# A change to a kernel

A Trainium2 kernel in raw Bass for eight cores. Each change is traced through the code before it is run; then its result is given, and at the end why.

## The inputs

From the reference program:

~~~python
kernel_name = 'mk_decoder_preln_d2_seqx_r4_1bd807'
~~~

The reference program's inputs, by name, type and shape, before any split over the cores:

~~~text
x: float32 [8, 256, 256]
ctx_1024: float32 [8, 77, 256]
mask_1x1xSxS2_fk1: float32 [1, 1, 256, 77]
L0_attn_w_qkv: float32 [768, 256]
L0_attn_b_qkv: float32 [768]
L0_attn_qn_w: float32 [16]
L0_attn_kn_w: float32 [16]
L0_attn_w_proj: float32 [256, 256]
L0_attn_b_proj: float32 [256]
L0_xattn_Wq: float32 [256, 256]
L0_xattn_Wk: float32 [256, 256]
L0_xattn_Wv: float32 [256, 256]
L0_xattn_gq: float32 [16]
L0_xattn_bq: float32 [16]
L0_xattn_gk: float32 [16]
L0_xattn_bk: float32 [16]
L0_xattn_Wo: float32 [256, 256]
L0_xattn_bo: float32 [256]
L0_ffn_centroids: float32 [16, 256]
L0_ffn_expert_biases: float32 [16]
L0_ffn_Wr: float32 [16, 256, 256]
L0_ffn_br: float32 [16, 256]
L0_ffn_Ws: float32 [2, 256, 256]
L0_ffn_bs: float32 [2, 256]
L1_attn_Wq: float32 [256, 256]
L1_attn_bq: float32 [256]
L1_attn_Wk: float32 [256, 256]
L1_attn_bk: float32 [256]
L1_attn_Wv: float32 [256, 256]
L1_attn_bv: float32 [256]
L1_attn_Wo: float32 [256, 256]
L1_attn_bo: float32 [256]
L1_attn_head_mask: float32 [16]
L1_xattn_wq_w: float32 [256, 256]
L1_xattn_wq_b: float32 [256]
L1_xattn_wk_w: float32 [256, 256]
L1_xattn_wk_b: float32 [256]
L1_xattn_wv_w: float32 [256, 256]
L1_xattn_wv_b: float32 [256]
L1_xattn_dense_w: float32 [256, 256]
L1_xattn_dense_b: float32 [256]
L1_ffn_sim_matrix: float32 [256, 8]
L1_ffn_gates: float32 [8]
L1_ffn_q_proj: float32 [8, 256, 128]
L1_ffn_k_proj: float32 [8, 256, 128]
L1_ffn_v_proj: float32 [8, 256, 128]
L1_ffn_o_proj: float32 [8, 128, 256]
~~~

## The kernel

This version passes the check below. Parts that the changes do not touch are left out, as marked.

~~~python
import numpy as np
from contextlib import ExitStack
import concourse.bass as bass
from concourse import mybir
fp32 = mybir.dt.float32
fp32r = mybir.dt.float32r
bf16 = mybir.dt.bfloat16
ALU = mybir.AluOpType
ACT = mybir.ActivationFunctionType
AX = mybir.AxisListType
CORES = 8
S, C = 256, 256
SK = 77
H, DH = 16, 16
P = 128
T = S // P
# ... lines 17 to 22 left out
N_ROUTED, N_ATTN = 16, 8
# ... lines 24 to 33 left out
    engine.nop(nofuse=True)
# ... lines 35 to 41 left out
class Norm:
# ... lines 43 to 69 left out
    def centre_parts(self, dve, bank, t):
        nc, shared = self.nc, self.shared
        nc.vector.scalar_tensor_tensor(shared.xc[:, t], bank[:, 0:C], bank[:, C:C + 1], shared.xc[:, t], ALU.add, ALU.add).then_inc(shared.xc_done, 1)
    def add_x(self, dve, t):
        x = self.shared.x
        self.nc.vector.tensor_tensor(x[:, t, :], self.parts[t][:, 0:C], x[:, t, :], ALU.add).then_inc(self.x_added, 1)
    def wait_added(self, engine, t):
        engine.wait_ge(self.x_added, t + 1)
    def scale(self, pool):
        nc, shared = self.nc, self.shared
        for t in range(T):
            n = self.tiles + t + 1
            pool.wait_ge(shared.moments_done, n)
            nc.gpsimd.tensor_scalar(shared.var_eps[:, t:t + 1], shared.mean_var[:, t, 1:2], LN_EPS, None, ALU.add).then_inc(shared.var_eps_done, 1)
# ... lines 84 to 86 left out
    def scale_quickly(self, act, t):
# ... lines 88 to 91 left out
        nc.scalar.activation(shared.rstd[:, t:t + 1], shared.var_eps[:, t:t + 1], ACT.Exp, scale=-0.5).then_inc(shared.rstd_done, 1)
# ... lines 93 to 97 left out
    def transposed(self, act, bank, t):
        act.wait_ge(self.shared.xc_t_in_psum, self.tiles + t + 1)
        self.nc.scalar.activation(self.shared.xc_t[:, :, tile(t)], bank, ACT.Copy).then_inc(self.shared.xc_t_done, 1)
# ... lines 101 to 116 left out
def maxima_until(n):
    return MAXIMA_ORDER.index(n) + 1
def self_attention(nc, shared, name, norm, following, wqkv, wo, wait_weights, wait_late, wait_values, columns=None, values_bias=None, biases=None,
# ... lines 120 to 122 left out
    with ExitStack() as ctx:
        def sb(n, shape, dt=fp32):
            return ctx.enter_context(nc.sbuf_tensor(f"{name}_{n}", shape, dt))
        def ps(n, shape, dt=fp32):
            return ctx.enter_context(nc.psum_tensor(f"{name}_{n}", shape, dt))
        def signal(n):
            shared.signals.append(nc.alloc_semaphore(f"{name}_{n}"))
            return shared.signals[-1]
# ... lines 131 to 203 left out
        def sync(sp):
            if opening:
                opening.sync(sp)
            if start_others:
                start_others(sp)
        def gpsimd(pool):
            if opening:
                opening.gpsimd(pool)
                norm.scale(pool)
# ... lines 213 to 224 left out
            if not normed:
                wait_values(pool)
                pool.wait_ge(v_copied, 1)
                nc.gpsimd.tensor_tensor(v[:, :, :, 0:DH], v[:, :, :, 0:DH],
                                        values_bias.rearrange("p (h d) -> p h d", d=DH).unsqueeze(1).broadcast_to([P, T, H, DH]), ALU.add).then_inc(v_done, 1)
# ... lines 230 to 232 left out
        def tensor(pe):
# ... lines 234 to 257 left out
            def wait_max_place(n):
                if n in BEFORE_IN_PLACE:
                    pe.wait_ge(max_done, maxima_until(BEFORE_IN_PLACE[n]))
                elif n == 0 and normed:
                    wait_copied(pe)
                elif n <= 1:
                    norm.wait_transposed(pe, T - 1)
                elif n == 4:
                    pe.wait_ge(q_t_done, 1)
                elif n == 5:
# ... lines 268 to 274 left out
            def wait_scores(heads_of):
                for n in heads_of:
# ... lines 277 to 279 left out
                    elif n < 13:
# ... lines 281 to 324 left out
            def weigh(g):
# ... lines 326 to 328 left out
                elif g < G - 1:
# ... lines 330 to 411 left out
        def scalar(act):
# ... lines 413 to 415 left out
            def head_rms(t):
                act.wait_ge(ms_done, t + 1)
                nc.scalar.activation(head_ln[:, t, :], head_ms[:, t, :], ACT.Ln, bias=shared.rms_eps[:, :], scale=1.0 / DH)\
                    .then_inc(ln_ms_done, 1)
                act.wait_ge(ln_ms_done, t + 1)
                nc.scalar.activation(head_rs[:, t, :], head_ln[:, t, :], ACT.Exp, scale=-0.5).then_inc(head_rs_done, 1)
            def copy_q(m):
                if normed:
                    act.wait_ge(q_t_in_psum, CT * (T - 1) + m + 1)
                    nc.scalar.activation(q_t[:, m, :], q_t_bank[m], ACT.Copy).then_inc(q_t_done, 1)
# ... lines 426 to 428 left out
            def copy_keys(e):
                if normed:
                    act.wait_ge(k_t_in_psum, CT * T)
                    act.wait_ge(key_gain_done, 1)
                    nc.scalar.activation(k_t[e][:, 1, :], k_t_bank[1], ACT.Copy, scale=key_gain[:, e:e + 1]).then_inc(k_t_done[1], 1)
                else:
                    act.wait_ge(k_t_in_psum, CT)
                    nc.scalar.activation(k_t[e][:, 1, :], k_t_bank[1], ACT.Identity, bias=columns[:, 1, 1 + e:2 + e],
                                         scale=shared.parity[:, e:e + 1]).then_inc(k_t_done[1], 1)
            def copy_values():
                act.wait_ge(v_in_psum, T)
                act.wait_ge(v_ones_done, 1)
                nc.scalar.activation(v[:, :, :, 0:DH], v_bank[:, :, :].rearrange("p t (h d) -> p t h d", d=DH), ACT.Copy).then_inc(v_copied, 1)
            def copy_max_rows(g):
                act.wait_ge(max_rows_in_psum, g + 1)
                nc.scalar.activation(max_rows[:, g, :], max_rows_bank, ACT.Copy).then_inc(max_rows_done, 1)
            def exponentials(n):
                act.wait_ge(scores_in_psum[n % HG], n // HG + 1)
                nc.scalar.activation(probs[:, n], score_place[n][:, :, :], ACT.Exp, scale=SCALE).then_inc(probs_done, 1)
            def reciprocal(g):
# ... lines 449 to 451 left out
                nc.scalar.activation(den[:, g], log_den[:, g], ACT.Exp, scale=-1.0).then_inc(recip_done, 1)
# ... lines 453 to 500 left out
        def vector(dve):
            def projected(t):
                dve.wait_ge(qk_in_psum, t + 1)
                norm.wait_scaled(dve, t)
                nc.vector.scalar_tensor_tensor(qk[:, t], qk_bank[t][:, :, :], rstd[:, t:t + 1], biases[:, 0:2 * C].rearrange("p (a c) -> p a c", a=2),
                                               ALU.mult, ALU.add).then_inc(qk_done, 1)
            def mean_squares(t):
                dve.wait_ge(sq_done, t + 1)
                nc.vector.tensor_reduce(head_ms[:, t, :], qk_sq[:, t].rearrange("p (h d) -> p h d", d=DH), AX.X, ALU.add)\
# ... lines 510 to 515 left out
            def values(t):
                dve.wait_ge(v_in_psum, T)
                dve.wait_ge(v_ones_done, 1)
                nc.vector.scalar_tensor_tensor(v[:, t, :, 0:DH], v_bank[:, t, :].rearrange("p (h d) -> p h d", d=DH), rstd[:, t:t + 1],
                                               biases[:, 2 * C:3 * C].rearrange("p (h d) -> p h d", d=DH), ALU.mult, ALU.add).then_inc(v_done, 1)
            def copy_keys(e):
# ... lines 522 to 525 left out
                else:
                    dve.wait_ge(k_t_in_psum, 1)
                    nc.vector.tensor_scalar(k_t[e][:, 0, :], k_t_bank[0], shared.parity[:, e:e + 1], columns[:, 0, 1 + e:2 + e],
                                            ALU.mult, ALU.add).then_inc(k_t_done[0], 1)
# ... lines 530 to 603 left out
def negative_means(nc, dve, wo, sums, sums_done, means_done):
    nc.vector.tensor_reduce(sums[:, :], wo[:, :, 0:C], AX.X, ALU.add).then_inc(sums_done, 1)
    dve.wait_ge(sums_done, 1)
    nc.vector.tensor_scalar(wo[:, :, C], sums[:, :], -1.0 / C, None, ALU.mult).then_inc(means_done, 1)
def finish_layer(nc, dve, x, out_bank, out_in_psum, x_done, following):
# ... lines 609 to 613 left out
    for t in range(T):
        dve.wait_ge(out_in_psum, t + 1)
        nc.vector.tensor_tensor(x[:, t, :], out_bank[t][:, 0:C], x[:, t, :], ALU.add).then_inc(x_done, 1)
# ... lines 617 to 620 left out
class NormedContextKeys:
    def __init__(self, nc, shared, name, wkv, wq, wait, wait_wq, gain, offset):
        self.wait, self.wait_wq = wait, wait_wq
# ... lines 624 to 633 left out
    def copy(self, act, bank):
        act.wait_ge(self.in_psum, 1)
        self.nc.scalar.activation(self.shared.ctx_kv[0:SK, :], bank[0:SK, :], ACT.Copy).then_inc(self.copied, 1)
    def prepare(self, pool):
# ... lines 638 to 649 left out
        def sum_heads(out, src, n):
            halves = shared.ctx_halves[0:n, 0:src.shape[1], :]
            half = DH // 2
            step(ops.tensor_tensor(halves, src[:, :, 0:half], src[:, :, half:DH], ALU.add))
            while half > 2:
                half //= 2
                step(ops.tensor_tensor(halves[:, :, 0:half], halves[:, :, 0:half], halves[:, :, half:2 * half], ALU.add))
            step(ops.tensor_tensor(out, halves[:, :, 0], halves[:, :, 1], ALU.add))
# ... lines 658 to 667 left out
        step(ops.tensor_scalar(sums, sums, 1.0 / DH, LN_EPS, ALU.mult, ALU.add))
# ... lines 669 to 682 left out
    def copy_keys(self, act, bank):
        act.wait_ge(self.k_t_in_psum, 1)
        for e in range(2):
            self.nc.scalar.activation(self.k_t[:, e, :, :], bank, ACT.Identity, bias=self.offset[:, e:e + 1], scale=self.gain[:, e:e + 1])\
# ... lines 687 to 691 left out
class ContextKeys:
    def __init__(self, nc, shared, name, wkv, wait, columns, values_bias):
        self.nc, self.shared, self.wkv, self.wait, self.columns, self.values_bias = nc, shared, wkv, wait, columns, values_bias
# ... lines 695 to 708 left out
    def copy(self, dve, bank):
        dve.wait_ge(self.in_psum, 1)
        for m in range(CT):
            for e in range(2):
                self.nc.vector.tensor_scalar(self.k_t[:, e, m, :], bank[:, m * SK:(m + 1) * SK], self.shared.parity[:, e:e + 1],
                                             self.columns[:, m, 1 + e:2 + e], ALU.mult, ALU.add).then_inc(self.copied, 1)
# ... lines 715 to 718 left out
def cross_attention(nc, shared, name, norm, following, keys, wq, wo, wait_late, columns, mask=None, at_start=None, at_end=None, w_split=None, router=None, attention_weights=None,
# ... lines 720 to 723 left out
    with ExitStack() as ctx:
        def sb(n, shape, dt=fp32):
            return ctx.enter_context(nc.sbuf_tensor(f"{name}_{n}", shape, dt))
        def ps(n, shape, dt=fp32):
            return ctx.enter_context(nc.psum_tensor(f"{name}_{n}", shape, dt))
        def signal(n):
            shared.signals.append(nc.alloc_semaphore(f"{name}_{n}"))
            return shared.signals[-1]
# ... lines 732 to 793 left out
        def shift(engine, g):
            flat = "p t h s -> p (t h) s"
            return engine.tensor_tensor(shifted[:, g].rearrange(flat), masked_scores[:, g].rearrange(flat),
                                        neg_max[:, g].rearrange("p t h -> p (t h)").unsqueeze(2).broadcast_to([P, T * HG, SK]), ALU.add)
        def sync(sp):
            pass
        def gpsimd(pool):
# ... lines 801 to 811 left out
            else:
                norm.scale(pool)
# ... lines 814 to 945 left out
        def scalar(act):
            def square(t):
                act.wait_ge(q_in_psum, t + 1)
                norm.wait_scaled(act, t)
                nc.scalar.activation(q_sq[:, t, :], q_bank[t][:, 0:C], ACT.Square, scale=rstd[:, t:t + 1]).then_inc(sq_done, 1)
            def head_norm(t):
                act.wait_ge(ss_done, t + 1)
                nc.scalar.activation(head_ln[:, t, :], head_ss[:, t, :], ACT.Ln, bias=shared.ln_eps[:, :], scale=1.0 / DH).then_inc(ln_done, 1)
                act.wait_ge(ln_done, t + 1)
                nc.scalar.activation(head_rs[:, t, :], head_ln[:, t, :], ACT.Exp, scale=-0.5).then_inc(head_rs_done, 1)
# ... lines 956 to 958 left out
            def sigmoids(g):
                act.wait_ge(scores_in_psum[g], 1)
                nc.scalar.activation(probs[:, heads(g), :], key_scores[g], ACT.Sigmoid, scale=SCALE).then_inc(probs_done, 1)
# ... lines 962 to 964 left out
            def reciprocals(n, first, last):
# ... lines 966 to 968 left out
                nc.scalar.activation(den[:, first:last], log_den[:, first:last], ACT.Exp, scale=-1.0).then_inc(recip_done, 1)
# ... lines 970 to 985 left out
            else:
# ... lines 987 to 998 left out
                nc.scalar.activation(q_t[:, 1, :], q_t_bank[1], ACT.Identity, scale=columns[:, 0:1], bias=columns[:, 1:2]).then_inc(q_t_done[1], 1)
# ... lines 1000 to 1003 left out
        def vector(dve):
            def sum_squares(t):
                dve.wait_ge(sq_done, t + 1)
                nc.vector.tensor_reduce(head_ss[:, t, :], q_sq[:, t].rearrange("p (h d) -> p h d", d=DH), AX.X, ALU.add).then_inc(ss_done, 1)
# ... lines 1008 to 1012 left out
            def copy_q(m):
                if masked:
                    dve.wait_ge(q_in_psum, m + 1)
                    nc.vector.tensor_scalar(q_t[:, m, :], q_t_bank[m], columns[:, m, 0:1], None, ALU.add).then_inc(q_t_done[m], 1)
                else:
                    dve.wait_ge(q_t_in_psum, CT * (T - 1) + m + 1)
                    nc.vector.tensor_scalar(q_t[:, m, :], q_t_bank[m], columns[:, 0:1], columns[:, 1:2], ALU.mult, ALU.add).then_inc(q_t_done[m], 1)
            def mask_scores(g, t):
                dve.wait_ge(scores_in_psum[g], t + 1)
                nc.vector.scalar_tensor_tensor(masked_scores[:, g, t], token_scores[g][:, t], SCALE,
                                               mask[:, t, :].unsqueeze(1).broadcast_to([P, HG, SK]), ALU.mult, ALU.add).then_inc(masked_done, 1)
# ... lines 1024 to 1033 left out
            def copy_attn(g):
                dve.wait_ge(attn_in_psum, g + 1)
                nc.vector.tensor_scalar(attn[:, g], attn_bank[g], shared.bias_row, None, ALU.add).then_inc(attn_done, 1)
# ... lines 1037 to 1076 left out
class ExpertWeights:
    def __init__(self, nc, weights, high, low, wait):
        self.nc, self.weights, self.high, self.low, self.wait = nc, weights, high, low, wait
        self.high_done = nc.alloc_semaphore("f0_w_high_done")
        self.low_done = nc.alloc_semaphore("f0_w_low_done")
    def round_high(self, act, pair):
        self.nc.scalar.activation(self.high[pair], self.weights[pair], ACT.Copy).then_inc(self.high_done, 1)
# ... lines 1084 to 1087 left out
def shared_and_routed_experts(nc, shared, name, norm, following, wait_weights, wait_shared, w_split, centroids, bias, ws, wb, at_end):
    x = shared.x
    PAIRS = N_ROUTED // 2
    USES = PAIRS * T
    order = [(pair, t) for pair in range(PAIRS - 2) for t in range(T)] + [(pair, t) for t in range(T) for pair in (PAIRS - 2, PAIRS - 1)]
    added_until = {use: max([n for n in range(use) if order[n][1] == order[use][1]], default=-1) + 1 for use in range(USES)}
    with ExitStack() as ctx:
        def sb(n, shape, dt=fp32):
            return ctx.enter_context(nc.sbuf_tensor(f"{name}_{n}", shape, dt))
        def ps(n, shape, dt=fp32):
            return ctx.enter_context(nc.psum_tensor(f"{name}_{n}", shape, dt))
        def signal(n):
            shared.signals.append(nc.alloc_semaphore(f"{name}_{n}"))
            return shared.signals[-1]
# ... lines 1102 to 1105 left out
        for pair in range(EARLY_PAIRS, PAIRS):
# ... lines 1107 to 1120 left out
        acc = sb("acc", [P, T, C])
# ... lines 1122 to 1148 left out
        first_added = signal("first_added")
        pair_added = signal("pair_added")
        def sync(sp):
            pass
        def gpsimd(pool):
# ... lines 1154 to 1159 left out
            norm.scale(pool)
# ... lines 1161 to 1165 left out
            for pair in range(EARLY_PAIRS, PAIRS):
                w_split.take_low(pool, pair)
            at_end(pool)
        def tensor(pe):
# ... lines 1170 to 1193 left out
            def experts(n):
# ... lines 1195 to 1202 left out
                if n == USES - 1:
                    pe.wait_ge(pair_added, n - BANKS + 2)
                    for one in range(2):
                        for k, (u_part, w_part) in enumerate(products):
# ... lines 1207 to 1211 left out
                for k, (u_part, w_part) in enumerate(products):
# ... lines 1213 to 1233 left out
        def scalar(act):
            for t in range(T):
                norm.transposed(act, u_t_bank[t], t)
            for t in range(T):
                nc.scalar.activation(u_high[:, :, tile(t)], u_t_bank[t], ACT.Copy).then_inc(u_high_done, 1)
# ... lines 1239 to 1243 left out
            for pair in range(EARLY_PAIRS + 1, PAIRS):
                w_split.round_high(act, pair)
            act.wait_ge(gates_t_in_psum, 1)
            nc.scalar.activation(gates_t[:, :], gates_bank[:, :], ACT.Copy).then_inc(gates_t_done, 1)
            for t in range(T):
                following.scale_quickly(act, t)
        def vector(dve):
# ... lines 1251 to 1254 left out
            def route():
                dve.wait_ge(logits_in_psum, 1)
                for t in range(T):
                    norm.wait_scaled(dve, t)
                    nc.vector.scalar_tensor_tensor(logits[:, t, :], logits_bank[:, t, :], rstd[:, t:t + 1], bias[:, :], ALU.mult, ALU.add)\
# ... lines 1260 to 1285 left out
            def add_u(t):
                nc.vector.scalar_tensor_tensor(acc[:, t, :], xc[:, t, :], rstd[:, t:t + 1], x[:, t, :], ALU.mult, ALU.add).then_inc(shared_added, 1)
            def add_shared(t):
                dve.wait_ge(shared_in_psum, 1)
                dve.wait_ge(pair_added, ADDED_AT - T + t + 1)
                nc.vector.scalar_tensor_tensor(acc[:, t, :], shared_bank[:, t, :], rstd[:, t:t + 1], acc[:, t, :], ALU.mult, ALU.add)\
                    .then_inc(shared_added, 1)
            def add_biases(t):
                dve.wait_ge(biases_in_psum, 1)
                dve.wait_ge(shared_added, T + t + 1)
                nc.vector.tensor_tensor(acc[:, t, :], bias_bank[:, t, :], acc[:, t, :], ALU.add).then_inc(shared_added, 1)
            def add_experts(n):
                pair, t = order[n]
                e = 2 * pair
                for k in range(2):
                    dve.wait_ge(expert_in_psum, n + 1 + (k if n == USES - 1 else 0))
                    if k == 1:
                        dve.wait_ge(first_added, n + 1)
                    elif n < T:
                        dve.wait_ge(shared_added, t + 1)
                        dve.wait_ge(scaled_gates_done, T)
                    elif ADDED_AT <= n < ADDED_AT + T:
# ... lines 1308 to 1310 left out
                    dst = x[:, t, :] if pair == PAIRS - 1 and k == 1 else acc[:, t, :]
                    product = last_bank[k] if n == USES - 1 else expert_bank[n % BANKS][:, k * C:(k + 1) * C]
                    nc.vector.scalar_tensor_tensor(dst, product, scaled_gates[:, t, e + k:e + k + 1],
                                                   acc[:, t, :], ALU.mult, ALU.add).then_inc((first_added, pair_added)[k], 1)
# ... lines 1315 to 1324 left out
            for n in range(USES):
# ... lines 1326 to 1331 left out
                if order[n][0] == PAIRS - 1:
# ... lines 1333 to 1342 left out
class AttentionWeights:
    def __init__(self, nc, weights, high, low, wait):
        self.nc, self.weights, self.high, self.low, self.wait = nc, weights, high, low, wait
# ... lines 1346 to 1352 left out
    def round_by_scalar(self, act, i):
        if i == BY_VECTOR:
            self.wait(act)
        self.nc.scalar.activation(self.high[:, :, i], self.weights[:, :, i], ACT.Copy).then_inc(self.high_by_scalar, 1)
# ... lines 1357 to 1369 left out
class Router:
    def __init__(self, nc, shared, sim, gate, wait, wait_ones):
        self.nc, self.shared, self.sim, self.gate, self.wait, self.wait_ones = nc, shared, sim, gate, wait, wait_ones
        self.sq_done, self.in_psum, self.floor_done, self.norm_done, self.sim_done, self.gate_done = (
            nc.alloc_semaphore(f"router_{n}") for n in ("sq_done", "in_psum", "floor_done", "norm_done", "sim_done", "gate_done"))
    def square(self, act):
        self.wait(act)
        self.nc.scalar.activation(self.shared.sim_sq[:, :, :], self.sim[:, :, :], ACT.Square).then_inc(self.sq_done, 1)
        self.nc.scalar.activation(self.gate[:, :], self.gate[:, :], ACT.Exp, scale=-1.0).then_inc(self.gate_done, 1)
# ... lines 1379 to 1384 left out
    def floor(self, dve):
# ... lines 1386 to 1388 left out
        self.nc.vector.tensor_scalar(self.gate[:, :], self.gate[:, :], 1.0, None, ALU.add).then_inc(self.gate_done, 1)
# ... lines 1390 to 1399 left out
        pool.wait_ge(self.sim_done, 1)
def attention_of_experts(nc, shared, name, norm, router, w_split, wo, causal, store, wait_weights, wait_constants):
    x = shared.x
    sim, gate = router.sim, router.gate
    with ExitStack() as ctx:
        def sb(n, shape, dt=fp32):
            return ctx.enter_context(nc.sbuf_tensor(f"{name}_{n}", shape, dt))
        def ps(n, shape, dt=fp32):
            return ctx.enter_context(nc.psum_tensor(f"{name}_{n}", shape, dt))
        def signal(n):
            shared.signals.append(nc.alloc_semaphore(f"{name}_{n}"))
            return shared.signals[-1]
        xc, u_t, rstd = norm.xc, norm.xc_t, norm.rstd
        u_high = sb("u_high", [P, CT, S], fp32r)
        u_low = sb("u_low", [P, CT, S], fp32r)
        var_rstd = sb("var_rstd", [P, T])
        norm_sq = sb("norm_sq", [P, T])
        norm_sq_eps = sb("norm_sq_eps", [P, T])
        norm_recip = sb("norm_recip", [P, T])
        logit_scale = sb("logit_scale", [P, T])
        scaled_experts = sb("scaled_experts", [P, T, N_ATTN])
        logits = sb("logits", [P, T, N_ATTN + 7])
        fallback = sb("fallback", [P, T, 1])
        top = sb("top", [P, T, 8])
        best_two = sb("best_two", [P, T, 8])
        others = sb("others", [P, T, N_ATTN + 7])
        experts = sb("experts", [P, T, N_ATTN])
        gated = sb("gated", [P, T, N_ATTN])
        absent = sb("absent", [P, T, N_ATTN])
        gated_used = sb("gated_used", [P, T, N_ATTN])
        masked_logits = sb("masked_logits", [P, T, N_ATTN])
        neg_top = sb("neg_top", [P, T])
        route_exps = sb("route_exps", [P, T, N_ATTN])
        route_total = sb("route_total", [P, T])
        route_recip = sb("route_recip", [P, T])
        weights = sb("weights", [P, T, N_ATTN])
        out_weights = sb("out_weights", [P, T, N_ATTN])
        qkv = sb("qkv", [P, T, 3, P])
        qk_t = sb("qk_t", [P, 2, S])
        scores = sb("scores", [P, 3, P])
        neg_max = sb("neg_max", [P, T])
        exps = sb("exps", [P, 3, P])
        total = sb("total", [P, T])
        recip = sb("recip", [P, T])
# ... lines 1444 to 1449 stand in the diff
        scores_bank = ps("scores_bank", [P, 4, P])
        attn_bank = ps("attn_bank", [P, 2, S])
        logits_bank = route_bank[:, 0, 0:T * N_ATTN].rearrange("p (t e) -> p t e", t=T)
        in_front = [ring[0][:, :], ring[1][:, :], qk_t_bank[:, :, :].rearrange("p a s -> p (a s)"), scores_bank[:, :, :].rearrange("p a k -> p (a k)"),
                    attn_bank[:, :, :].rearrange("p a s -> p (a s)"), ring[2][:, :], ring[3][:, :]]
        used_again = {IN_FRONT: 0, IN_FRONT + 1: 1, IN_FRONT + 2: 5, IN_FRONT + 3: 6}
        def bank_of(use):
            return in_front[use] if use < IN_FRONT else ring[(use - IN_FRONT) % RING][:, :]
        def wait_bank(pe, use):
            if use >= IN_FRONT:
                pe.wait_ge(ring_used, used_again.get(use, use - RING) + 1)
        u_t_bank = [ring[RING - T + t][:, 0:C].rearrange("p (c s) -> p c s", c=CT) for t in range(T)]
        exps_t_bank = route_bank[:, 0:3, :]
        constants_done = signal("constants_done")
        u_high_done = signal("u_high_done")
        u_low_done = signal("u_low_done")
        var_rstd_done = signal("var_rstd_done")
        norm_sq_done = signal("norm_sq_done")
        norm_eps_done = signal("norm_eps_done")
        norm_done = signal("norm_done")
        logit_scale_done = signal("logit_scale_done")
        scaled_experts_done = signal("scaled_experts_done")
        logits_in_psum = signal("logits_in_psum")
        logits_done = signal("logits_done")
        top_done = signal("top_done")
        best_two_done = signal("best_two_done")
        others_done = signal("others_done")
        fallback_done = signal("fallback_done")
        experts_done = signal("experts_done")
        gated_done = signal("gated_done")
        absent_done = signal("absent_done")
        gated_used_done = signal("gated_used_done")
        masked_logits_done = signal("masked_logits_done")
        neg_top_done = signal("neg_top_done")
        route_exps_done = signal("route_exps_done")
        route_recip_done = signal("route_recip_done")
        weights_done = signal("weights_done")
        ring_filled = signal("ring_filled")
        ring_used = signal("ring_used")
        qk_t_in_psum = signal("qk_t_in_psum")
        qk_t_done = signal("qk_t_done")
        scores_in_psum = signal("scores_in_psum")
        scores_done = signal("scores_done")
        max_done = signal("max_done")
        exps_done = signal("exps_done")
        exps_t_in_psum = signal("exps_t_in_psum")
        exps_t_done = signal("exps_t_done")
        attn_in_psum = signal("attn_in_psum")
        attn_done = signal("attn_done")
        recip_done = signal("recip_done")
        out_weights_done = signal("out_weights_done")
# ... lines 1501 to 1515 stand in the diff
                norm.wait_scaled(pool, T - 1)
                nc.gpsimd.tensor_tensor(var_rstd[:, :], shared.mean_var[:, :, 1], rstd[:, :], ALU.mult).then_inc(var_rstd_done, 1)
                pool.wait_ge(var_rstd_done, 1)
                nc.gpsimd.tensor_tensor(norm_sq[:, :], var_rstd[:, :], rstd[:, :], ALU.mult).then_inc(norm_sq_done, 1)
                pool.wait_ge(norm_sq_done, 1)
                nc.gpsimd.tensor_scalar(norm_sq_eps[:, :], norm_sq[:, :], float(C), NORM_EPS ** 2, ALU.mult, ALU.max).then_inc(norm_eps_done, 1)
                pool.wait_ge(norm_eps_done, 1)
                nc.gpsimd.tensor_tensor(norm_recip[:, :], norm_sq_eps[:, :], shared.neg_half[:, 0:T], ALU.pow).then_inc(norm_done, 1)
                pool.wait_ge(norm_done, 1)
                nc.gpsimd.tensor_tensor(logit_scale[:, :], norm_recip[:, :], rstd[:, :], ALU.mult).then_inc(logit_scale_done, 1)
            norm.scale(pool)
            token_norms()
# ... lines 1528 to 1533 stand in the diff
                pe.wait_ge(router.sim_done, 1)
                for t in range(T):
                    for c in range(CT):
                        last = nc.tensor.matmul(logits_bank[:, t, :], u_t[:, c, tile(t)], sim[:, c, :], start=(c == 0), stop=(c == CT - 1))
                last.then_inc(logits_in_psum, 1)
            def project(t, i):
                use = t * N_ATTN + i
                bank = bank_of(use)[:, 0:3 * P]
                wait_bank(pe, use)
                if use >= IN_FRONT - T:
                    norm.wait_transposed(pe, T - 1)
                    pe.wait_ge(u_low_done, T)
                if use == 3:
                    norm.wait_added(pe, T - 1)
                pe.wait_ge(u_high_done, t + 1)
                w_split.wait_parts(pe, i)
                products = ((u_high, w_split.high), (u_low, w_split.high), (u_high, w_split.low))
                for k, (u_part, w_part) in enumerate(products):
                    if k == 1:
                        pe.wait_ge(u_low_done, t + 1)
                    for c in range(CT):
                        last = nc.tensor.matmul(bank, u_part[:, c, tile(t)], w_part[:, c, i, :, :].rearrange("p n d -> p (n d)"),
                                                start=(k == 0 and c == 0), stop=(k == len(products) - 1 and c == CT - 1))
                last.then_inc(ring_filled, 1)
            def project_group(kind, group):
                use = USE_OF[kind, group]
                wait_bank(pe, use)
                products = ((u_high, w_split.high), (u_low, w_split.high), (u_high, w_split.low))
                for k, (u_part, w_part) in enumerate(products):
                    for c in range(CT):
                        if kind == "qk":
                            moving = w_part[:, c, 2 * group:2 * group + 2, 0:2, :].rearrange("p e n d -> p e (n d)")
                        else:
                            moving = w_part[:, c, 4 * group:4 * group + 4, 2, :]
                        last = nc.tensor.matmul(bank_of(use), u_part[:, c, tile(1)], moving,
                                                start=(k == 0 and c == 0), stop=(k == len(products) - 1 and c == CT - 1))
                last.then_inc(ring_filled, 1)
            def transpose_qk(t):
                pe.wait_ge(ring_used, N_ATTN if t == 0 else USE_OF["qk", QK_GROUPS - 1] + 1)
                if t == 1:
                    pe.wait_ge(qk_t_done, 1)
                for which in range(2):
                    last = nc.tensor.transpose(qk_t_bank[:, which, tile(t)], qkv[:, t, which, :], shared.ident[:, :])
                last.then_inc(qk_t_in_psum, 1)
            def attend(t):
# ... lines 1579 to 1593 left out
            def weigh(t):
                pe.wait_ge(exps_t_done, t + 1)
                if t == 1:
                    pe.wait_ge(attn_done, 1)
                    pe.wait_ge(ring_used, USE_OF["v", V_GROUPS - 1] + 1)
# ... lines 1599 to 1602 left out
            def output(t, pair):
                use = OUTPUT_USE[t, pair]
                pe.wait_ge(attn_done, t + 1)
                wait_bank(pe, use)
                nc.tensor.matmul(bank_of(use), attn_t[:, tile(t)], wo[:, 2 * pair:2 * pair + 2, :].rearrange("p a c -> p (a c)"),
                                 start=True, stop=True).then_inc(ring_filled, 1)
# ... lines 1609 to 1615 left out
                    route()
            project_group("qk", 0)
            transpose_qk(0)
            project_group("qk", 1)
            attend(0)
            project_group("qk", 2)
            transpose_exps(0)
            project_group("v", 0)
            weigh(0)
            project_group("qk", 3)
            output(0, 0)
            transpose_qk(1)
            project_group("v", 1)
            attend(1)
            output(0, 1)
            output(0, 2)
            transpose_exps(1)
            output(0, 3)
            weigh(1)
            for pair in range(PAIRS):
                output(1, pair)
        def scalar(act):
            def round_u(t):
                nc.scalar.activation(u_high[:, :, tile(t)], u_t_bank[t], ACT.Copy).then_inc(u_high_done, 1)
            def exponentials_of_routes():
                act.wait_ge(neg_top_done, 1)
                for t in range(T):
                    nc.scalar.activation(route_exps[:, t, :], masked_logits[:, t, :], ACT.Exp, bias=neg_top[:, t:t + 1],
                                         accum_out=route_total[:, t:t + 1]).then_inc(route_exps_done, 1)
            def copy_qk_t(t):
                act.wait_ge(qk_t_in_psum, t + 1)
                nc.scalar.activation(qk_t[:, :, tile(t)], qk_t_bank[:, :, tile(t)], ACT.Copy).then_inc(qk_t_done, 1)
            def exponentials(t):
                act.wait_ge(max_done, t + 1)
                nc.scalar.activation(exps[:, TILES_OF[t], :], scores[:, TILES_OF[t], :], ACT.Exp, bias=neg_max[:, t:t + 1],
                                     accum_out=total[:, t:t + 1]).then_inc(exps_done, 1)
            def copy_exps_t(t):
                act.wait_ge(exps_t_in_psum, t + 1)
                nc.scalar.activation(exps_t[:, TILES_OF[t], :], exps_t_bank[:, TILES_OF[t], :], ACT.Copy).then_inc(exps_t_done, 1)
            def copy_attn(t):
                act.wait_ge(attn_in_psum, t + 1)
                nc.scalar.activation(attn_t[:, tile(t)], attn_bank[:, 0, tile(t)], ACT.Copy).then_inc(attn_done, 1)
            norm.transposed(act, u_t_bank[0], 0)
            round_u(0)
# ... lines 1660 to 1670 stand in the diff
                nc.vector.tensor_tensor(u_low[:, :, tile(t)], u_t_bank[t], u_high[:, :, tile(t)].bitcast(fp32), ALU.subtract).then_inc(u_low_done, 1)
            def choose():
                dve.wait_ge(logits_in_psum, 1)
                dve.wait_ge(router.gate_done, 3)
                dve.wait_ge(logit_scale_done, 1)
                for t in range(T):
                    nc.vector.scalar_tensor_tensor(logits[:, t, 0:N_ATTN], logits_bank[:, t, :], logit_scale[:, t:t + 1],
                                                   gate[:, :], ALU.mult, ALU.subtract).then_inc(logits_done, 1)
                dve.wait_ge(logits_done, T)
                dve.wait_ge(constants_done, 2)
                for t in range(T):
                    nc.vector.max(top[:, t, :], logits[:, t, :]).then_inc(top_done, 1)
                dve.wait_ge(top_done, T)
                nc.vector.tensor_scalar(fallback[:, :, :], top[:, :, 0:1], 0.0, 8.0, ALU.is_le, ALU.mult).then_inc(fallback_done, 1)
                nc.vector.tensor_copy(best_two[:, :, 0:1], top[:, :, 0:1]).then_inc(best_two_done, 1)
                dve.wait_ge(fallback_done, 1)
                nc.vector.scalar_tensor_tensor(best_two[:, :, 1:2], fallback[:, :, :], -4.0, top[:, :, 1:2], ALU.add, ALU.min).then_inc(best_two_done, 1)
                dve.wait_ge(best_two_done, 2)
                wait_apart(dve)
                for t in range(T):
                    nc.vector.match_replace(others[:, t, :], best_two[:, t, :], logits[:, t, :], 4.0).then_inc(others_done, 1)
                for t in range(T):
                    dve.wait_ge(others_done, t + 1)
                    nc.vector.tensor_scalar(scaled_experts[:, t, :], others[:, t, 0:N_ATTN], 0.0, rstd[:, t:t + 1], ALU.is_gt, ALU.mult)\
                        .then_inc(scaled_experts_done, 1)
                dve.wait_ge(scaled_experts_done, T)
            def route_logits():
                nc.vector.tensor_scalar(experts[:, :, :], others[:, :, 0:N_ATTN], 0.0, None, ALU.is_gt).then_inc(experts_done, 1)
                nc.vector.tensor_scalar(gated[:, :, :], logits[:, :, 0:N_ATTN], 0.0, None, ALU.max).then_inc(gated_done, 1)
                dve.wait_ge(experts_done, 1)
                nc.vector.tensor_scalar(absent[:, :, :], experts[:, :, :], 1.0, 1e9, ALU.subtract, ALU.mult).then_inc(absent_done, 1)
                dve.wait_ge(gated_done, 1)
                nc.vector.tensor_tensor(gated_used[:, :, :], gated[:, :, :], experts[:, :, :], ALU.mult).then_inc(gated_used_done, 1)
                dve.wait_ge(absent_done, 1)
                dve.wait_ge(gated_used_done, 1)
                nc.vector.tensor_tensor(masked_logits[:, :, :], absent[:, :, :], gated_used[:, :, :], ALU.add).then_inc(masked_logits_done, 1)
                dve.wait_ge(masked_logits_done, 1)
                nc.vector.tensor_reduce(neg_top[:, :], masked_logits[:, :, :], AX.X, ALU.max, negate=True).then_inc(neg_top_done, 1)
            def route_weights():
                dve.wait_ge(route_exps_done, T)
                nc.vector.reciprocal(route_recip[:, :], route_total[:, :]).then_inc(route_recip_done, 1)
                dve.wait_ge(route_recip_done, 1)
                for t in range(T):
                    nc.vector.scalar_tensor_tensor(weights[:, t, :], route_exps[:, t, :], route_recip[:, t:t + 1], experts[:, t, :],
                                                   ALU.mult, ALU.mult).then_inc(weights_done, 1)
            def add_projected(t, i):
                use = t * N_ATTN + i
                dve.wait_ge(ring_filled, use + 1)
                expert = scaled_experts[:, t, i:i + 1]
                total_t = qkv[:, t].rearrange("p a d -> p (a d)")
                if i == 0:
                    nc.vector.tensor_scalar(total_t, bank_of(use)[:, 0:3 * P], expert, None, ALU.mult).then_inc(ring_used, 1)
                else:
                    dve.wait_ge(ring_used, use)
                    nc.vector.scalar_tensor_tensor(total_t, bank_of(use)[:, 0:3 * P], expert, total_t, ALU.mult, ALU.add)\
                        .then_inc(ring_used, 1)
            def add_group(kind, group):
                use = USE_OF[kind, group]
                size, per = (2, 2 * P) if kind == "qk" else (4, P)
                dve.wait_ge(ring_filled, use + 1)
                total_1 = qkv[:, 1, 0:2, :].rearrange("p a d -> p (a d)") if kind == "qk" else qkv[:, 1, 2, :]
                added = qk_added if kind == "qk" else v_added
                for k in range(size):
                    i = size * group + k
                    expert = scaled_experts[:, 1, i:i + 1]
                    bank = bank_of(use)[:, k * per:(k + 1) * per]
                    signal_of = ring_used if k == size - 1 else added
                    if i == 0:
                        nc.vector.tensor_scalar(total_1, bank, expert, None, ALU.mult).then_inc(signal_of, 1)
                    else:
                        if k == 0:
                            dve.wait_ge(ring_used, USE_OF[kind, group - 1] + 1)
                        else:
                            dve.wait_ge(added, (size - 1) * group + k)
                        nc.vector.scalar_tensor_tensor(total_1, bank, expert, total_1, ALU.mult, ALU.add).then_inc(signal_of, 1)
            def maximum(t):
                tiles = TILES_OF[t]
                dve.wait_ge(scores_in_psum, t + 1)
                wait_constants(dve)
                nc.vector.scalar_tensor_tensor(scores[:, tiles, :], scores_bank[:, tiles, :], P ** -0.5, causal[:, tiles, :], ALU.mult, ALU.add)\
                    .then_inc(scores_done, 1)
                dve.wait_ge(scores_done, t + 1)
                nc.vector.tensor_reduce(neg_max[:, t:t + 1], scores[:, tiles, :], AX.XY, ALU.max, negate=True).then_inc(max_done, 1)
            def weights_of_outputs(t):
                dve.wait_ge(exps_done, t + 1)
                nc.vector.reciprocal(recip[:, t:t + 1], total[:, t:t + 1]).then_inc(recip_done, 1)
                dve.wait_ge(recip_done, t + 1)
                dve.wait_ge(weights_done, T)
                nc.vector.tensor_scalar(out_weights[:, t, :], weights[:, t, :], recip[:, t:t + 1], None, ALU.mult).then_inc(out_weights_done, 1)
                dve.wait_ge(out_weights_done, t + 1)
            def add_output(t, pair):
                use = OUTPUT_USE[t, pair]
                bank = bank_of(use).rearrange("p (a c) -> p a c", a=2)
# ... lines 1764 to 1776 stand in the diff
            for t in range(T):
                norm.add_x(dve, t)
            norm.wait_added(dve, T - 1)
            choose()
            for i in range(N_ATTN):
                add_projected(0, i)
            route_logits()
            add_group("qk", 0)
            maximum(0)
            add_group("qk", 1)
            route_weights()
            add_group("qk", 2)
            weights_of_outputs(0)
            add_group("v", 0)
            add_group("qk", 3)
            add_output(0, 0)
            add_group("v", 1)
            maximum(1)
            add_output(0, 1)
            add_output(0, 2)
# ... lines 1797 to 1803 stand in the diff
        def sb(n, shape, dt=fp32):
            return ctx.enter_context(nc.sbuf_tensor(n, shape, dt))
        class Shared:
            pass
        shared = Shared()
        shared.signals = []
        shared.x = sb("x_res", [P, T, C])
        shared.sim_sq = sb("sim_sq", [P, CT, N_ATTN])
        shared.sim_norm = sb("sim_norm", [P, N_ATTN])
        shared.stats = sb("stats", [P, T, 6])
        shared.mean_var = sb("mean_var", [P, T, 2])
        shared.var_eps = sb("var_eps", [P, T])
        shared.rstd = sb("rstd", [P, T])
        shared.xc = sb("xc", [P, T, C])
        shared.xc_t = sb("xc_t", [P, CT, S])
        shared.ident = sb("ident", [P, P])
        shared.ident_bf = sb("ident_bf", [P, P], bf16)
        shared.ones = sb("ones", [P, P])
        shared.neg_half = sb("neg_half", [P, T * H])
        shared.rms_eps = sb("rms_eps", [P, 1])
        shared.ln_eps = sb("ln_eps", [P, 1])
        shared.bias_row = shared.ident[:, DH:DH + 1]
        shared.ctx_t = sb("ctx_t", [P, CT, SK])
        shared.ctx_kv = sb("ctx_kv", [P, 2 * C])
        shared.ctx_work = sb("ctx_work", [P, C])
        shared.ctx_halves = sb("ctx_halves", [P, CT * H, DH // 2])
        shared.ctx_sums = sb("ctx_sums", [P, H])
        shared.wq_sums = sb("wq_sums", [P, CT * H])
        shared.ctx_k_t = sb("ctx_k_t", [P, 2, CT, SK])
        shared.ctx_v = sb("ctx_v", [SK, H, 2 * DH])
        shared.next_ctx_k_t = sb("next_ctx_k_t", [P, 2, CT, SK])
        shared.next_ctx_v = sb("next_ctx_v", [SK, H, 2 * DH])
        shared.selector = sb("selector", [P, P], bf16)
        warm = sb("warm", [P, S], bf16)
        columns = sb("columns", [P, COLUMNS])
        shared.parity = columns[:, 0:2]
        of_a1, of_x1 = (columns[:, 11 + n * 3 * CT:11 + (n + 1) * 3 * CT].rearrange("p (m n) -> p m n", m=CT) for n in range(2))
        experts = sb("experts", [P, CT * (N_ROUTED + 1) * C])
        f0 = dict(centroids=sb("f0_centroids", [P, CT, N_ROUTED]), bias=sb("f0_bias", [P, N_ROUTED]), wb=sb("f0_wb", [N_ROUTED + 2, C]),
                  wr=experts[:, 0:CT * N_ROUTED * C].rearrange("p (a e c) -> p a e c", a=CT, e=N_ROUTED),
                  ws=experts[:, CT * N_ROUTED * C:].rearrange("p (a c) -> p a c", a=CT))
        a1 = dict(wqkv=sb("a1_wqkv", [P, CT, 3 * C]), wo=sb("a1_wo", [P, G, C]), columns=of_a1, values_bias=sb("a1_values_bias", [P, C])[:, :])
        head_mask = sb("a1_head_mask", [P, G])
        x1 = dict(wq=sb("x1_wq", [P, CT, C]), wkv=sb("x1_wkv", [P, CT, 2 * C]), wo=sb("x1_wo", [P, G, C + 1]),
                  mask=sb("x1_mask", [P, T, SK]))
# ... lines 1849 to 1916 left out
        def start_loads(sp, *layers):
            for layer in layers:
                for dst, src in loads[layer]:
                    sp.dma_start(dst, src).then_inc(loaded[layer], 16)
# ... lines 1921 to 1926 left out
        class Opening:
            @staticmethod
            def sync(sp):
                start_loads(sp, "first")
                sp.wait_ge(row_cleared, 1)
                start_loads(sp, "row", "a0_values", "ctx", "columns", "x0", "a0_late", "x0_late", "next_keys", "f0", "rest")
# ... lines 1933 to 1978 left out
            def copy_row(act, banks, n):
                part = SPREAD[n]
                act.wait_ge(row_in_psum, n + 1)
                nc.scalar.activation(biases[:, part], banks[n][:, 0:part.stop - part.start], ACT.Copy).then_inc(row_done, 1)
        def prepare_shared_weights(pool):
            wait_loaded("f0")(pool)
            nc.gpsimd.tensor_tensor(f0["ws"], ws_pair[:, :, 0, :], ws_pair[:, :, 1, :], ALU.add).then_inc(shared_weights_done, 1)
            pool.wait_ge(shared_weights_done, 1)
            nc.gpsimd.tensor_scalar(f0["ws"], f0["ws"], 0.5, None, ALU.mult).then_inc(shared_weights_done, 1)
        def prepare_later_layers(pool):
            nc.gpsimd.memset(f1["causal"][:, :, :], 0.0).then_inc(causal_done, 1)
            for n, diagonal in enumerate((0, 2)):
# ... lines 1991 to 2000 left out
        def store(sp, t):
            sp.dma_start(out.rearrange(by_tile, p=P)[:, t, :], shared.x[:, t, :]).then_inc(stored, 16)
# ... lines 2003 to 2018 left out
        def run(layers, closing=None):
            with nc.Block() as block:
                @block.sync
                def _(sp):
                    for layer in layers:
                        layer.sync(sp)
                    if closing:
                        closing(sp)
# ... lines 2027 to 2042 left out
        def wait_all(sp):
            sp.wait_ge(stored, 16 * T)
            for layer in loads:
                wait_loaded(layer)(sp)
# ... lines 2047 to 2079 left out
        run([
            self_attention(nc, shared, "a1", norms[3], norms[4], start_others=lambda sp: start_loads(sp, "f1"), w_split=attention_weights, next_means=x1_means,
# ... lines 2082 to 2162 left out
~~~

## The check

Each version is built for the chip and then run in the instruction-level simulator with its race detector on. The run must end, and the outputs must be finite and agree with the reference within bounds. A version can fail by a data race, a semaphore race, a deadlock, NaN or inf, wrong values, a read of memory that it has not written, or a refusal by the build. The simulator fills memory that was never written with NaN and refuses most reads of bytes that still belong to an earlier tile. The race detector takes semaphore waits and drains, with what follows from them, as order. Queue order serves between TensorE's matmuls and transposes, except in the row-tile case below; on another engine it does not order a compute instruction's write after an earlier compute instruction's read, whatever the distance. It also counts as data races, when nothing orders them, two engines on one PSUM bank and 32-partition quadrant, reads included; two matmuls from different row tiles of one tiling mode into one bank and quadrant; and two Pool instructions in which different Q7 cores both read or both write the same 16 partitions, the cores being counted from each operand's start partition. A wait on an engine's compute instruction covers its earlier compute instructions. Most reads of SBUF or PSUM bytes last written under another tensor's name are refused, padding included.

## Change 1, to the kernel above

~~~diff
--- before.py
+++ after.py
@@ -1444,6 +1444,8 @@
         exps_t = sb("exps_t", [P, 3, P])
         attn_t = sb("attn_t", [P, S])
         acc = sb("acc", [P, T, C])
+        by_act = sb("by_act", [P, 2, C])
+        by_act_sum = sb("by_act_sum", [P, C])
         ring = [ps(f"ring{n}", [P, 4 * P]) for n in range(RING)]
         qk_t_bank = ps("qk_t_bank", [P, 2, S])
         route_bank = ps("route_bank", [P, 4, P])
@@ -1501,15 +1503,20 @@
         first_added = signal("first_added")
         qk_added = signal("qk_added")
         v_added = signal("v_added")
+        by_act_done = signal("by_act_done")
+        by_act_summed = signal("by_act_summed")
+        sum_added = signal("sum_added")
         PAIRS = N_ATTN // 2
         QK_GROUPS, V_GROUPS = N_ATTN // 2, N_ATTN // 4
         USE_OF = {("qk", 0): N_ATTN, ("qk", 1): N_ATTN + 1, ("qk", 2): N_ATTN + 2, ("v", 0): N_ATTN + 3, ("qk", 3): N_ATTN + 4, ("v", 1): N_ATTN + 5}
         PROJECTED = N_ATTN + QK_GROUPS + V_GROUPS
         USE_OF["v", 1] = PROJECTED
+        BY_ACT, OF_VECTOR = 1, (0, 2, 3)
         OUTPUT_USE = {(n // PAIRS, n % PAIRS): PROJECTED + n if n else PROJECTED - 1 for n in range(T * PAIRS)}
+        BEFORE_SUM = OUTPUT_USE[1, PAIRS - 1] - 1
         def sync(sp):
             for t in range(T):
-                sp.wait_ge(ring_used, OUTPUT_USE[t, PAIRS - 1] + 1)
+                sp.wait_ge(ring_used, OUTPUT_USE[t, PAIRS - 1] + 1 - (t == 1))
                 store(sp, t)
         def gpsimd(pool):
             def token_norms():
@@ -1528,6 +1535,8 @@
             nc.gpsimd.memset(logits[:, :, N_ATTN:], -4.0).then_inc(constants_done, 1)
             pool.wait_ge(constants_done, 1)
             nc.gpsimd.memset(best_two[:, :, 2:8], -4.0).then_inc(constants_done, 1)
+            pool.wait_ge(by_act_done, 2)
+            nc.gpsimd.tensor_tensor(by_act_sum[:, :], by_act[:, 0, :], by_act[:, 1, :], ALU.add).then_inc(by_act_summed, 1)
         def tensor(pe):
             def route():
                 norm.wait_transposed(pe, T - 1)
@@ -1660,11 +1669,19 @@
             norm.transposed(act, u_t_bank[1], 1)
             round_u(1)
             exponentials_of_routes()
+            def scale_outputs():
+                act.wait_ge(out_weights_done, T)
+                use = OUTPUT_USE[1, BY_ACT]
+                act.wait_ge(ring_filled, use + 1)
+                for k in range(2):
+                    nc.scalar.activation(by_act[:, k, :], bank_of(use)[:, k * C:(k + 1) * C], ACT.Copy,
+                                         scale=out_weights[:, 1, 2 * BY_ACT + k:2 * BY_ACT + k + 1]).then_inc(by_act_done, 1)
             for t in range(T):
                 copy_qk_t(t)
                 exponentials(t)
                 copy_exps_t(t)
                 copy_attn(t)
+            scale_outputs()
         def vector(dve):
             def take_u_low(t):
                 dve.wait_ge(u_high_done, t + 1)
@@ -1764,13 +1781,21 @@
                 dve.wait_ge(ring_filled, use + 1)
                 for k in range(2):
                     if k == 1:
-                        dve.wait_ge(first_added, t * PAIRS + pair + 1)
+                        dve.wait_ge(first_added, t * PAIRS + (pair + 1 if t == 0 else OF_VECTOR.index(pair) + 1))
+                    elif t == 1 and pair == PAIRS - 1:
+                        dve.wait_ge(sum_added, 1)
+                    elif t == 1 and pair >= 1:
+                        dve.wait_ge(ring_used, BEFORE_SUM - 1)
                     elif pair >= 1:
                         dve.wait_ge(ring_used, OUTPUT_USE[t, pair - 1] + 1)
                     src = x[:, t, :] if pair == 0 and k == 0 else acc[:, t, :]
                     dst = x[:, t, :] if pair == PAIRS - 1 and k == 1 else acc[:, t, :]
                     nc.vector.scalar_tensor_tensor(dst, bank[:, k, :], out_weights[:, t, 2 * pair + k:2 * pair + k + 1], src, ALU.mult, ALU.add)\
                         .then_inc((first_added, ring_used)[k], 1)
+            def add_sum_by_act():
+                dve.wait_ge(by_act_summed, 1)
+                dve.wait_ge(ring_used, BEFORE_SUM)
+                nc.vector.tensor_tensor(acc[:, 1, :], by_act_sum[:, :], acc[:, 1, :], ALU.add).then_inc(sum_added, 1)
             for t in range(T):
                 norm.moments(dve, t)
                 take_u_low(t)
@@ -1797,7 +1822,10 @@
             add_output(0, 3)
             weights_of_outputs(1)
             for pair in range(PAIRS):
-                add_output(1, pair)
+                if pair == PAIRS - 1:
+                    add_sum_by_act()
+                if pair != BY_ACT:
+                    add_output(1, pair)
         return Layer(sync, gpsimd, tensor, scalar, vector)
 def decoder(nc, w, out):
     with ExitStack() as ctx:
~~~

### Trace

1. The diff, hunk by hunk.
 - SBUF: `by_act` [P,2,256] fp32 (2 KiB per partition) and `by_act_sum` [P,256] (1 KiB), after `acc`.
 - Three semaphores: `by_act_done`, `by_act_summed`, `sum_added`. Constants `BY_ACT = 1`, `OF_VECTOR = (0, 2, 3)`, `BEFORE_SUM`. The store wait for t=1 drops by one.
 - Pool tail: wait `by_act_done` 2, then one add into `by_act_sum`.
 - Scalar tail: `scale_outputs`, two scaled Copies from the PSUM bank of output (1,1) into `by_act`.
 - Vector, `add_output`: new waits for t=1; `add_sum_by_act` added.
 - Vector loop: the sum is added before pair 3, and pair 1 is skipped.

2. Use numbers. `N_ATTN` = 8, so attention `PAIRS` = 4, `QK_GROUPS` = 4 and `V_GROUPS` = 2. `PROJECTED` = 8+4+2 = 14. qk groups take uses 8, 9, 10 and 12; v0 takes 11; v1 is rewritten to 14. `OUTPUT_USE[0,0]` = 13, then (0,1..3) = 15, 16, 17 and (1,0..3) = 18, 19, 20, 21. `BEFORE_SUM` = 21 − 1 = 20.

3. Banks. `RING` is set in unprinted lines, but four other full-bank tensors are declared (`qk_t_bank`, `route_bank`, `scores_bank`, `attn_bank`), and `in_front` names ring[0] to ring[3] among seven entries. Eight banks give RING = 4 and IN_FRONT = 7. `bank_of` then puts use 18 in ring[3], 19 in ring[0], 20 in ring[1] and 21 in ring[2].

4. Does skipping pair 1 starve a `ring_used` wait on TensorE? `wait_bank` asks `use - RING + 1`: uses 18 to 21 ask 15, 16, 17 and 18. Vector gives 18 increments for uses 0 to 17, all before the t=1 loop. `weigh(1)` asks 15 and `transpose_qk(1)` asks 13. No printed TensorE wait needs the missing increment.

5. `ring_used` in the last loop. Before it: 18. (1,0) gives 19, (1,2) gives 20, (1,3) gives 21. The store for t=1 asks `OUTPUT_USE[1, 3] + 1 - 1` = 21, which only the final write of x[:,1] produces, since one engine makes all the increments. For t=0 it still asks 18, reached by use 17. A count of 20 cannot release the store early.

6. `first_added`. The four t=0 outputs leave it at 4; their k=1 waits are `pair + 1` = 1..4, as before. For t=1, (1,0) k=0 makes it 5 and the wait is 4+0+1 = 5. Pair 2 makes 6, wait 4+1+1 = 6. Pair 3 makes 7, wait 4+2+1 = 7. Each wait names exactly its own k=0 write.

7. The k=0 waits on `acc[:, 1]`. Pair 0 has `src` = x, so no earlier `acc[:,1]` value is read. Pair 2, k=0 takes `elif t == 1 and pair >= 1`: `ring_used` ≥ 19, which is (1,0) k=1 done. `add_sum_by_act` asks ≥ 20, which is (1,2) k=1 done. Pair 3, k=0 is caught first by the `sum_added` branch. The Trainium skill's Vector page says DRAIN does not make a same-engine read-after-write safe, so these waits are needed, and every link of the chain has one.

8. Can ScalarE read ring[0] before use 19 lands? It waits `ring_filled` ≥ 20. TensorE issues uses 8, 9, 10, 11, 12, 13, 14, 15, 16, 17, 18 and on, in numeric order, each with one increment; `project` covers 0 to 7. The 20th increment is therefore use 19's matmul completing. The PSUM page states that matmuls complete in program order.

9. Bank sharing on ring[0]. The previous tenant is use 15, read by Vector; TensorE's write of use 19 waited `ring_used` ≥ 16. The next tenant would be use 23, which does not exist. While ScalarE reads ring[0], TensorE may write ring[1] or ring[2] and Vector reads ring[3] or ring[1]. No two engines meet on one bank.

10. `out_weights[:, 1, 2:4]`: ScalarE waits `out_weights_done` ≥ 2, given once per `weights_of_outputs(t)`. t=1 comes second on Vector, so both are complete. Columns 2·1+k = 2, 3 match output (1,1)'s experts. The Copy with a [P,1] `scale` operand has the same form as `scale=key_gain[:, e:e + 1]`, and the PSUM page lets ScalarE read PSUM.

11. Does a cycle appear? ScalarE runs `copy_attn(1)` before `scale_outputs`, so TensorE's outputs with t=1 can proceed. `weights_of_outputs(1)` needs `exps_done` 2, already issued ahead on ScalarE, and precedes the Vector loop. Pool waits only for ScalarE. Vector waits for Pool after (1,2), which needs only TensorE. Nothing upstream waits for `sum_added`. The chain is acyclic.

12. Pool's add takes two SBUF operands over 128 partitions, legal there; all cores stay on their own partitions. `by_act_done` ≥ 2 covers both Copies, which together fill [P,2,256]. `by_act_sum` is written whole before Vector reads it after `by_act_summed`. The wait sits last on Pool, behind both `constants_done` memsets, so it delays nobody.

13. Do the new addresses overlap memory of an earlier layer in the same Block? Each layer's stack closes when it returns, so this is possible. The ScalarE write, however, follows `out_weights_done` 2 and `ring_filled` 20. Those descend from Vector, from TensorE, and from Pool's `logit_scale_done` through `choose`; earlier work on those engines is covered. Pool's write follows ScalarE. Old accesses by Vector, TensorE and Pool are thus ordered, and the new names are fully overwritten before being read.

14. Values. Pair 1's two products are summed and added once; x, pair 0, pair 2, the sum and pair 3 give the same total in fp32 with different association. Nothing is counted twice.

15. Space and semaphores. Growth is 3 KiB in this layer and three semaphores; the declarations needed for either total are partly left out, so neither can be formed. `scale_outputs` is defined before its call, and the constants precede every closure that uses them.

16. Weighing. No printed line yields a fault. The riskiest new access is ScalarE's read of ring[0] for use 19; `act.wait_ge(ring_filled, use + 1)` closes it, with no later writer of that bank. The residual risk is the unseen budget for space and semaphores. The forecast is a pass.

Verdict before the run: it passes the check (chance of passing: 90 in 100).

### Result

The version passed the check.

## Why change 1 passed

A near version failed with a data race:

~~~text
PsumBankConflict: PSUM bank conflict (core 0): DVE READ(f1_ring0) and the earlier Activation READ(f1_ring0) both use PSUM bank 0, partitions 0-31, and nothing orders them: the earlier instruction is Activation instruction #150 and engine DVE is only synchronized with Activation instructions through #149.
Prior Instruction I-2307 : ACT Activation wait:S[f1_ring_filled]>=20 out=[dt.float32@f1_by_act_set:[[512, 128], [1, 256]]] in=[dt.float32@f1_ring0_set+256:[[512, 128], [1, 256]], 0, dt.float32@f1_out_weights_set+11:[[16, 128], [1, 1]], 0] func=ActivationFunctionType.Copy  update:S[f1_by_act_done]++1
[cut]
~~~

From that version to this one (the hunks that bear on the fault; 4 others are left out):

~~~diff
--- before.py
+++ after.py
@@ -1671,9 +1672,9 @@
             def scale_outputs():
                 act.wait_ge(out_weights_done, T)
-                for n, pair in enumerate(BY_ACT):
-                    use = OUTPUT_USE[1, pair]
-                    act.wait_ge(ring_filled, use + 1)
-                    nc.scalar.activation(by_act[:, n, :], bank_of(use)[:, C:2 * C], ACT.Copy, scale=out_weights[:, 1, 2 * pair + 1:2 * pair + 2])\
-                        .then_inc(by_act_done, 1)
+                use = OUTPUT_USE[1, BY_ACT]
+                act.wait_ge(ring_filled, use + 1)
+                for k in range(2):
+                    nc.scalar.activation(by_act[:, k, :], bank_of(use)[:, k * C:(k + 1) * C], ACT.Copy,
+                                         scale=out_weights[:, 1, 2 * BY_ACT + k:2 * BY_ACT + k + 1]).then_inc(by_act_done, 1)
             for t in range(T):
                 copy_qk_t(t)
@@ -1790,13 +1793,8 @@
                     nc.vector.scalar_tensor_tensor(dst, bank[:, k, :], out_weights[:, t, 2 * pair + k:2 * pair + k + 1], src, ALU.mult, ALU.add)\
                         .then_inc((first_added, ring_used)[k], 1)
-            def add_output_shared(pair):
-                use = OUTPUT_USE[1, pair]
-                if pair not in BY_ACT:
-                    add_output(1, pair)
-                    return
-                dve.wait_ge(ring_filled, use + 1)
-                dve.wait_ge(ring_used, OUTPUT_USE[1, pair - 1] + 1)
-                nc.vector.scalar_tensor_tensor(acc[:, 1, :], bank_of(use)[:, 0:C], out_weights[:, 1, 2 * pair:2 * pair + 1], acc[:, 1, :],
-                                               ALU.mult, ALU.add).then_inc(ring_used, 1)
+            def add_sum_by_act():
+                dve.wait_ge(by_act_summed, 1)
+                dve.wait_ge(ring_used, BEFORE_SUM)
+                nc.vector.tensor_tensor(acc[:, 1, :], by_act_sum[:, :], acc[:, 1, :], ALU.add).then_inc(sum_added, 1)
             for t in range(T):
                 norm.moments(dve, t)
@@ -1824,10 +1822,9 @@
             add_output(0, 3)
             weights_of_outputs(1)
-            for pair in range(PAIRS - 1):
-                add_output_shared(pair)
-            dve.wait_ge(by_act_summed, 1)
-            dve.wait_ge(ring_used, OUTPUT_USE[1, PAIRS - 2] + 1)
-            nc.vector.tensor_tensor(acc[:, 1, :], by_act_sum[:, :], acc[:, 1, :], ALU.add).then_inc(first_added, 1)
-            add_output(1, PAIRS - 1)
+            for pair in range(PAIRS):
+                if pair == PAIRS - 1:
+                    add_sum_by_act()
+                if pair != BY_ACT:
+                    add_output(1, pair)
         return Layer(sync, gpsimd, tensor, scalar, vector)
 def decoder(nc, w, out):
~~~

The easiest place to break is the bank of output (1,1): use 19, which is `ring[0]`. ScalarE now scales both halves there, while Vector works through the other t=1 outputs.

Vector's `if pair != BY_ACT:` keeps it from reading use 19 at all. Its previous tenant, use 15, is finished. The matmul into use 19 waits `ring_used` ≥ 16, and ScalarE waits `act.wait_ge(ring_filled, use + 1)`, which is 20. No later use returns to the bank.

The near version split that bank. ScalarE took `[:, C:2 * C]`, and `add_output_shared` had Vector read `[:, 0:C]` once the same matmul was done, with no wait between the two reads. The message shows the ScalarE read: I-2307, `wait:S[f1_ring_filled]>=20`, input `f1_ring0_set+256`, scale at `f1_out_weights_set+11` (8 + 3, so t=1, expert 3). The Vector instruction is cut; it is likely that `[:, 0:C]` read.

The deciding rule is on the Trainium skill's PSUM page and the message agrees: two engines on one bank and 32-partition quadrant collide, even read against read at disjoint columns.

Vector's sum into `acc[:, 1, :]` stays ordered by `ring_used` ≥ 20 before it and `sum_added` ≥ 1 after it.

The trace in hindsight. The forecast was right. Step 9 decided it: use 15 is drained through `ring_used` ≥ 16, use 23 does not exist, and Vector never touches `ring[0]` during the ScalarE reads. Recounted, the uses 18 to 21, the banks 3, 0, 1, 2 and the waits 19, 20 and 21 all hold. Step 3 inferred RING = 4, which unprinted lines set, from the printed bank declarations; the near message's `f1_ring0` at count 20 agrees with it. Step 13 on older tensors' addresses, and step 15 on space and semaphores, rested on left-out lines; the pass settles both for the simulator. A run on a chip: not run.

To carry over. When part of a PSUM evacuation moves to a second engine, check that the two engines never hold the same bank and quadrant without an ordering wait, even for reads of different columns; handing over the whole bank, as here, removes that overlap.
